# Reordering of the kernel tail: placement of the last output tile's scaling, merging of the batch-2 stores, and the order of a few rounding steps on the Pool and Vector queues

A Trainium2 kernel in raw Bass, reviewed for correctness before it was run.

## The reference

~~~python
import numpy as np
import jax
import jax.numpy as jnp
def _softmax(x, axis=-1):
    return jax.nn.softmax(x, axis=axis)
def _gelu(x):
    return jax.nn.gelu(x, approximate=True)
def _silu(x):
    return jax.nn.silu(x)
def _sigmoid(x):
    return jax.nn.sigmoid(x)
def _layernorm(x, axis=-1, eps=1e-05):
    m = jnp.mean(x, axis=axis, keepdims=True)
    v = jnp.var(x, axis=axis, keepdims=True)
    return (x - m) / jnp.sqrt(v + eps)
def _scatter_add(tgt, idx, src, axis=0):
    return tgt.at[idx].add(src)
def _segment_sum(src, seg, n):
    return jax.ops.segment_sum(src, seg, n)
kernel_name = 'mk_flamingo_gated_d1_seqx_r8_7c5b67'
def setup_inputs(seed: int=0):
    np.random.seed(seed)
    _w = jnp.asarray
    def _rec_inputs():
        import jax
        import jax.numpy as jnp
        _rk = jax.random.key(seed)
        x = 7.22e-05 + 1 * jax.random.normal(jax.random.fold_in(_rk, 1), (4, 256, 256), jnp.float32)
        _lenS = 256 - jax.random.randint(jax.random.fold_in(_rk, 7), (4,), 0, max(1, 256 // 4) + 1, jnp.int32)
        _lenS2 = 256 - jax.random.randint(jax.random.fold_in(_rk, 8), (4,), 0, max(1, 256 // 4) + 1, jnp.int32)
        _ctx_1024P = jax.random.normal(jax.random.fold_in(_rk, 11), (4, 16, 128), jnp.float32)
        _ctx_1024c = jax.random.dirichlet(jax.random.fold_in(_rk, 511), 0.3 * jnp.ones((16,), jnp.float32), (4, 256))
        _ctx_1024t = jnp.einsum('bsk,bkd->bsd', _ctx_1024c, _ctx_1024P)
        _ctx_1024t = _ctx_1024t * jax.lax.rsqrt(jnp.mean(jnp.square(_ctx_1024t)) + 1e-12) * 0.953939
        ctx_1024 = 2.81802e-05 + 1.00001 * (_ctx_1024t + 0.3 * jax.random.normal(jax.random.fold_in(_rk, 611), (4, 256, 128), jnp.float32))
        _g = jax.random.normal(jax.random.fold_in(_rk, 9001), (2, 1), jnp.float32)
        _g = jnp.sign(_g) * jnp.maximum(jnp.abs(_g), 1.0) + (_g == 0) * 1.0
        g_xattn = _g[0]
        g_ffn = _g[1]
        return (x, ctx_1024, g_xattn, g_ffn)
    x, ctx_1024, g_xattn, g_ffn = _rec_inputs()
    def _L0_xattn_setup():
        import jax, jax.numpy as jnp
        import numpy as np
        key = jax.random.key(seed)
        ks = jax.random.split(key, 6)
        B, L, N, C, D = (8, 64, 256, 128, 128)
        return {'teacher_logits': jax.random.normal(ks[0], (B, L, N), dtype=jnp.float32), 'teacher_features': jax.random.normal(ks[1], (B, N, C), dtype=jnp.float32), 'Wq': jax.random.normal(ks[2], (D, C), dtype=jnp.float32) * (1.0 / np.sqrt(C)), 'bq': jnp.zeros((D,), dtype=jnp.float32), 'Wk': jax.random.normal(ks[3], (D, C), dtype=jnp.float32) * (1.0 / np.sqrt(C)), 'bk': jnp.zeros((D,), dtype=jnp.float32)}
    _L0_xattn_all = _L0_xattn_setup()
    _L0_xattn_in = {k: v for k, v in _L0_xattn_all.items() if k in ('Wq', 'bq', 'Wk', 'bk')}
    del _L0_xattn_all
    def _L0_ffn_setup():
        import jax, jax.numpy as jnp
        import numpy as np
        BF16 = jnp.bfloat16
        E4M3 = jnp.float8_e4m3fn
        FEATURES = 256
        HIDDEN = 1024
        B, S = (4, 256)
        def _qdot(x, w, out_dtype=BF16):
            return jnp.dot(x.astype(E4M3), w.astype(E4M3), preferred_element_type=out_dtype)
        key = jax.random.key(seed)
        k1, k2, k3 = jax.random.split(key, 3)
        x = jax.random.normal(k1, (B, S, FEATURES), dtype=BF16)
        w_gating = jax.random.normal(k2, (2, FEATURES, HIDDEN), dtype=jnp.float32) / np.sqrt(FEATURES)
        w_linear = jax.random.normal(k3, (HIDDEN, FEATURES), dtype=jnp.float32) / np.sqrt(HIDDEN)
        return {'x': x, 'w_gating': w_gating, 'w_linear': w_linear}
    _L0_ffn_all = _L0_ffn_setup()
    _L0_ffn_in = {k: v for k, v in _L0_ffn_all.items() if k in ('w_gating', 'w_linear')}
    del _L0_ffn_all
    return {'x': x, 'ctx_1024': ctx_1024, 'g_xattn': g_xattn, 'g_ffn': g_ffn, 'L0_xattn_Wq': _L0_xattn_in['Wq'], 'L0_xattn_bq': _L0_xattn_in['bq'], 'L0_xattn_Wk': _L0_xattn_in['Wk'], 'L0_xattn_bk': _L0_xattn_in['bk'], 'L0_ffn_w_gating': _L0_ffn_in['w_gating'], 'L0_ffn_w_linear': _L0_ffn_in['w_linear']}
def reference(x, ctx_1024, g_xattn, g_ffn, L0_xattn_Wq, L0_xattn_bq, L0_xattn_Wk, L0_xattn_bk, L0_ffn_w_gating, L0_ffn_w_linear):
    import jax
    import jax.numpy as jnp
    def _L0_xattn_ref(teacher_logits, teacher_features, Wq, bq, Wk, bk):
        import jax, jax.numpy as jnp
        import numpy as np
        query = jnp.einsum('bnc,dc->bnd', teacher_features, Wq) + bq
        key = jnp.einsum('bnc,dc->bnd', teacher_features, Wk) + bk
        energy = jnp.einsum('bnd,bmd->bnm', query, key)
        attention = jax.nn.softmax(energy, axis=-1)
        x_m = jnp.einsum('bln,bmn->blm', teacher_logits, attention)
        return x_m
    def _L0_ffn_ref(x, w_gating, w_linear):
        import jax, jax.numpy as jnp
        import numpy as np
        BF16 = jnp.bfloat16
        E4M3 = jnp.float8_e4m3fn
        FEATURES = 256
        HIDDEN = 1024
        B, S = (4, 256)
        def _qdot(x, w, out_dtype=BF16):
            return jnp.dot(x.astype(E4M3), w.astype(E4M3), preferred_element_type=out_dtype)
        ff_gate = _qdot(x, w_gating[0])
        gate_value = jax.nn.gelu(ff_gate)
        ff1 = _qdot(x, w_gating[1])
        activations = gate_value * ff1
        outputs = _qdot(activations, w_linear)
        return outputs
    x = x + jnp.tanh(g_xattn[0]) * _L0_xattn_ref(_layernorm(x, axis=-1), ctx_1024, L0_xattn_Wq, L0_xattn_bq, L0_xattn_Wk, L0_xattn_bk)
    x = x + jnp.tanh(g_ffn[0]) * _L0_ffn_ref(_layernorm(x, axis=-1), L0_ffn_w_gating, L0_ffn_w_linear)
    return x
_drawn_inputs = setup_inputs
def setup_inputs(seed=0):
    import zlib
    import numpy as np
    out = dict(_drawn_inputs(seed))
    spreads = {'L0_xattn_bq': (0.0, 0.1), 'L0_xattn_bk': (0.0, 0.1)}
    factors = {}
    for name, (base, spread) in spreads.items():
        noise = np.random.default_rng([zlib.crc32(name.encode()), seed]).standard_normal(out[name].shape)
        drawn = base * np.exp(spread * noise) if base else spread * noise
        out[name] = jnp.asarray(drawn.astype(out[name].dtype))
    for name, factor in factors.items():
        out[name] = (out[name] * factor).astype(out[name].dtype)
    return out
~~~

## The kernel before

This version passed the check below.

~~~python
from contextlib import ExitStack
import concourse.bass as bass
from concourse import mybir
F32 = mybir.dt.float32
F16 = mybir.dt.float16
BF16 = mybir.dt.bfloat16
FP8 = mybir.dt.float8e4
U16 = mybir.dt.uint16
I32 = mybir.dt.int32
ALU = mybir.AluOpType
ACT = mybir.ActivationFunctionType
AX_X = mybir.AxisListType.X
P = 128
ACT_SCALE = 2.0 ** -8
ROUND_TO_E4M3 = 1.5 * 2.0 ** 30
WL_SLOPE = 2.0 ** 20 - 4
WL_OFFSET = 2.0 ** 14
def flamingo_block(nc, params_ctxT, x, xT, w_gating, w_linear, out):
    B, _, LT, D = x.shape
    KC, L = xT.shape[2], xT.shape[3]
    C = params_ctxT.shape[0]
    NPAR = 2 * C + 4
    NWG, _, _, _, WCOLS = w_gating.shape
    HT = w_linear.shape[1]
    assert L == LT * P and D == KC * P and C == P and 2 * L == 512
    JC = WCOLS // P
    GB = 2
    G = B // GB
    TOK = GB * L
    TT = TOK // P
    NAP = 3
    NAQ = 5
    LAG = 3
    EPS = 1e-5
    WLC = 1
    WARM_UP = 6
    CTX_CUTS = ((0, 1), (1, 2), (2, 4))
    SPLIT = 4
    STEPS = [divmod(n, HT) + (0, GB) for n in range(G * HT - SPLIT)]
    STEPS += [(G - 1, j, i, i + 1) for i in range(GB) for j in range(HT - SPLIT, HT)]
    S = len(STEPS)
    X_AFTER = (3, 6)
    ctx = ExitStack()
    with ctx:
        def sb(name, shape, dt):
            return ctx.enter_context(nc.sbuf_tensor(name, shape, dt))
        def sem(name):
            return ctx.enter_context(nc.semaphore(name))
        par = sb("par", [P, NPAR + B * L], F32)
        wqT, wkT = par[:, 0:P], par[:, P:2 * P]
        bq, bk = par[:, 2 * P:2 * P + 1], par[:, 2 * P + 1:2 * P + 2]
        gates = par[:, 2 * P + 2:2 * P + 4]
        cT = par[:, NPAR:]
        x_sb = sb("x_sb", [P, B, LT, D], F32)
        xT_sb = sb("xT_sb", [P, B, KC, L], F32)
        wg8 = sb("wg8", [P, NWG, KC, 2, WCOLS], FP8)
        wl32 = sb("wl32", [P, HT, D], F32)
        wl_exp = sb("wl_exp", [P, HT, D], F32)
        wl_big = sb("wl_big", [P, HT, D], F32)
        wl_sum = sb("wl_sum", [P, HT, D], F32)
        wl_q = sb("wl_q", [P, HT, D], BF16)
        idle = sb("idle", [P, TOK], BF16)
        table = sb("table", [P, 1], F32)
        ident = sb("ident", [P, P], F32)
        neg_half = sb("neg_half", [P, B, LT], F32)
        tg = sb("tg", [P, 2], F32)
        ntg = sb("ntg", [P, 1], F32)
        yscale = sb("yscale", [P, 1], F32)
        qT = sb("qT", [P, B * L], F32)
        kT = sb("kT", [P, B * L], F32)
        nmax = sb("nmax", [P, B, LT], F32)
        esum = sb("esum", [P, B, LT], F32)
        rsum = sb("rsum", [P, B, LT], F32)
        e = sb("e", [P, B, LT, L], F32)
        attn = sb("attn", [P, B, LT, L], F32)
        attnT = sb("attnT", [P, B, KC, D], F32)
        st1 = sb("st1", [P, B, LT, 6], F32)
        mv1 = sb("mv1", [P, B, LT, 2], F32)
        ve1 = sb("ve1", [P, B, LT], F32)
        r1 = sb("r1", [P, B, LT], F32)
        s1 = sb("s1", [P, B, LT], F32)
        nr1 = sb("nr1", [P, B, LT], F32)
        nms1 = sb("nms1", [P, B, LT], F32)
        xs = sb("xs", [P, B, LT, D], F32)
        x2 = sb("x2", [P, B, LT, D], F32)
        st2 = sb("st2", [P, B, LT, 6], F32)
        mv2 = sb("mv2", [P, B, LT, 2], F32)
        ve2 = sb("ve2", [P, B, LT], F32)
        r2 = sb("r2", [P, B, LT], F32)
        nm2 = sb("nm2", [P, B, LT], F32)
        nmr2 = sb("nmr2", [P, B, LT], F32)
        xh = sb("xh", [P, B, LT, D], F32)
        xq = sb("xq", [P, B // GB, KC, TOK], FP8)
        gl = sb("gl", [P, 2, TOK], BF16)
        ap = sb("ap", [P, NAP, TOK], F16)
        aq = sb("aq", [P, NAQ, TOK], F16)
        ys = sb("ys", [P, B, LT, D], F32)
        yo = sb("yo", [P, B, LT, D], F32)
        bank = [ctx.enter_context(nc.psum_tensor(f"bank{i}", [P, 512], F32)) for i in range(8)]
        def halves(t):
            return t[:, :].rearrange("p (a c) -> p a c", a=2)
        q_b = [bank[0], bank[1]]
        k_b = [bank[7], bank[5]]
        enrg = bank[2:6]
        turn_b = [bank[6], bank[1]]
        pv_b = [bank[7], bank[0]]
        gate_b = bank[2:4]
        up_b = bank[4:6]
        y_b = [bank[0:2], bank[6:8]]
        x2_b = [bank[6], bank[1], bank[6], bank[7]]
        s_ctx = [sem(f"s_ctx{c}") for c in range(len(CTX_CUTS))]
        s_x = [sem(f"s_x{b}") for b in range(B)]
        s_xT = [sem(f"s_xT{b}") for b in range(B)]
        s_wg = [sem(f"s_wg{c}") for c in range(NWG)]
        s_wl = [sem(f"s_wl{h}") for h in range(2)]
        ident_zero = sem("ident_zero")
        ident_ready = sem("ident_ready")
        consts_ready = sem("consts_ready")
        gates_ready = sem("gates_ready")
        yscale_ready = sem("yscale_ready")
        idle_ready = sem("idle_ready")
        ntg_ready = sem("ntg_ready")
        q_done = sem("q_done")
        k_done = sem("k_done")
        q_ready = sem("q_ready")
        k_ready = sem("k_ready")
        energy_done = sem("energy_done")
        max_ready = sem("max_ready")
        exp_ready = sem("exp_ready")
        rsum_ready = sem("rsum_ready")
        attn_ready = sem("attn_ready")
        pool_attn_ready = sem("pool_attn_ready")
        attn_turned = sem("attn_turned")
        attnT_ready = sem("attnT_ready")
        pv_done = sem("pv_done")
        st1_ready = sem("st1_ready")
        mv1_ready = sem("mv1_ready")
        ve1_ready = sem("ve1_ready")
        r1_ready = sem("r1_ready")
        nr1_ready = sem("nr1_ready")
        s1_ready = sem("s1_ready")
        nms1_ready = sem("nms1_ready")
        xs_ready = sem("xs_ready")
        act_xs_ready = sem("act_xs_ready")
        x2_ready = sem("x2_ready")
        st2_ready = sem("st2_ready")
        mv2_ready = sem("mv2_ready")
        ve2_ready = sem("ve2_ready")
        wl_exp_ready = sem("wl_exp_ready")
        wl_big_ready = sem("wl_big_ready")
        wl_sum_ready = sem("wl_sum_ready")
        wl_q_ready = sem("wl_q_ready")
        r2_ready = sem("r2_ready")
        nm2_ready = sem("nm2_ready")
        nmr2_ready = sem("nmr2_ready")
        xh_ready = sem("xh_ready")
        act_xh_ready = sem("act_xh_ready")
        xh_turned = sem("xh_turned")
        xq_ready = sem("xq_ready")
        gate_done = sem("gate_done")
        up_done = sem("up_done")
        gelu_ready = sem("gelu_ready")
        prod_ready = sem("prod_ready")
        aq_ready = sem("aq_ready")
        ffn2_done = sem("ffn2_done")
        scaled_ready = sem("scaled_ready")
        pool_y_ready = sem("pool_y_ready")
        y_ready = sem("y_ready")
        s_out = sem("s_out")
        def last_step(b):
            return max(s for s, (g, _, i0, i1) in enumerate(STEPS) if GB * g + i0 <= b < GB * g + i1)
        block = ctx.enter_context(nc.Block())
        @block.sync
        def _(sp):
            for c, (b0, b1) in enumerate(CTX_CUTS):
                cols = slice(NPAR + b0 * L if b0 else 0, NPAR + b1 * L)
                sp.dma_start(par[:, cols], params_ctxT[:, cols]).then_inc(s_ctx[c], 16)
            for b in range(B):
                sp.dma_start(x_sb[:, b], x[b]).then_inc(s_x[b], 16)
            def load_w_linear(h):
                half = slice(h * HT // 2, (h + 1) * HT // 2)
                sp.dma_start(wl32[:, half], w_linear[:, half]).then_inc(s_wl[h], 16)
            load_w_linear(0)
            for b in range(B):
                sp.dma_start(xT_sb[:, b], xT[b]).then_inc(s_xT[b], 16)
            load_w_linear(1)
            for k in range(GB * LT):
                b, t = divmod(k, LT)
                sp.wait_ge(pool_y_ready, k + 1)
                sp.dma_start(out[b, :, t], yo[:, b, t]).then_inc(s_out, 16)
            sp.wait_ge(pool_y_ready, GB * LT + 1)
            sp.dma_start(out[2, :, 1], yo[:, 2, 1]).then_inc(s_out, 16)
            sp.wait_ge(y_ready, 1)
            sp.dma_start(out[2, :, 0], yo[:, 2, 0]).then_inc(s_out, 16)
            for t in range(LT):
                sp.wait_ge(y_ready, t + 2)
                sp.dma_start(out[3, :, t], yo[:, 3, t]).then_inc(s_out, 16)
            sp.wait_ge(s_out, 16 * B * LT)
        @block.gpsimd
        def _(pool):
            nc.gpsimd.memset(neg_half[:, :, :], -0.5).then_inc(consts_ready, 1)
            nc.gpsimd.memset(ident[:, :], 0.0).then_inc(ident_zero, 1)
            pool.wait_ge(ident_zero, 1)
            nc.gpsimd.affine_select(out=ident[:, :], in_=ident[:, :], compare_op=ALU.not_equal, fill=1.0,
                                    base=0, pattern=[[-1, P]], channel_multiplier=1).then_inc(ident_ready, 1)
            def load_w_gating(c):
                pool.dma_start(wg8[:, c], w_gating[c]).then_inc(s_wg[c], 16)
            def shift_x(b):
                pool.wait_ge(nms1_ready, 1)
                for t in range(LT):
                    nc.gpsimd.tensor_scalar(xs[:, b, t], x_sb[:, b, t], 1.0, nms1[:, b, t:t + 1], ALU.mult,
                                            ALU.add).then_inc(xs_ready, 1)
            def scales1():
                pool.wait_ge(mv1_ready, LT * B)
                nc.gpsimd.tensor_scalar(ve1[:, :, :], mv1[:, :, :, 1], EPS, None, ALU.add).then_inc(ve1_ready, 1)
                pool.wait_ge(ve1_ready, 1)
                nc.gpsimd.tensor_tensor(r1[:, :, :], ve1[:, :, :], neg_half[:, :, :], ALU.pow).then_inc(r1_ready, 1)
                pool.wait_ge(r1_ready, 1)
                pool.wait_ge(ntg_ready, 1)
                nc.gpsimd.tensor_scalar(nr1[:, :, :], r1[:, :, :], ntg[:, 0:1], None, ALU.mult).then_inc(nr1_ready, 1)
                nc.gpsimd.tensor_scalar(s1[:, :, :], r1[:, :, :], tg[:, 0:1], None, ALU.mult).then_inc(s1_ready, 1)
                pool.wait_ge(nr1_ready, 1)
                nc.gpsimd.tensor_tensor(nms1[:, :, :], nr1[:, :, :], mv1[:, :, :, 0], ALU.mult).then_inc(nms1_ready, 1)
            def rstd2(b):
                pool.wait_ge(ve2_ready, b + 1)
                nc.gpsimd.tensor_tensor(r2[:, b], ve2[:, b], neg_half[:, 0], ALU.pow).then_inc(r2_ready, 1)
                if b >= 2:
                    pool.wait_ge(r2_ready, b + 1)
                    pool.wait_ge(nm2_ready, b - 1)
                    nc.gpsimd.tensor_tensor(nmr2[:, b], nm2[:, b], r2[:, b], ALU.mult).then_inc(nmr2_ready, 1)
            def normalise(b):
                pool.wait_ge(rsum_ready, b + 1)
                for t in range(LT):
                    nc.gpsimd.tensor_scalar(attn[:, b, t], e[:, b, t], rsum[:, b, t:t + 1], 1.0, ALU.mult,
                                            ALU.mult).then_inc(pool_attn_ready, 1)
            def add_residual(k):
                b, t = divmod(k, LT)
                pool.wait_ge(scaled_ready, b + 1)
                nc.gpsimd.tensor_tensor(yo[:, b, t], ys[:, b, t], x2[:, b, t], ALU.add).then_inc(pool_y_ready, 1)
            def wl_tile(t, c):
                return t[:, c * WLC:(c + 1) * WLC].rearrange("p j d -> p (j d)")
            def wl_constant(c):
                pool.wait_ge(wl_exp_ready, 2 * c * WLC // HT + 1)
                nc.gpsimd.tensor_scalar(wl_tile(wl_big, c), wl_tile(wl_exp, c), WL_SLOPE, WL_OFFSET, ALU.mult,
                                        ALU.add).then_inc(wl_big_ready, 1)
            def wl_up(c):
                pool.wait_ge(wl_big_ready, c + 1)
                nc.gpsimd.tensor_tensor(wl_tile(wl_sum, c), wl_tile(wl_big, c), wl_tile(wl32, c),
                                        ALU.add).then_inc(wl_sum_ready, 1)
            def wl_down(c):
                pool.wait_ge(wl_sum_ready, c + 1)
                nc.gpsimd.tensor_tensor(wl_tile(wl_q, c), wl_tile(wl_sum, c), wl_tile(wl_big, c),
                                        ALU.subtract).then_inc(wl_q_ready, 1)
            def round_wl(c):
                wl_constant(c)
                wl_up(c)
                wl_down(c)
            pool.wait_ge(s_ctx[1], 16)
            for c in range(NWG):
                load_w_gating(c)
            pool.wait_ge(consts_ready, 1)
            scales1()
            shift_x(0)
            shift_x(1)
            wl_constant(0)
            normalise(B - 1)
            wl_up(0)
            rstd2(0)
            wl_down(0)
            wl_constant(1)
            rstd2(1)
            wl_up(1)
            wl_down(1)
            round_wl(2)
            rstd2(2)
            round_wl(3)
            round_wl(4)
            rstd2(3)
            for c in range(5, HT // WLC):
                round_wl(c)
            for k in range(LT * GB):
                add_residual(k)
            pool.wait_ge(scaled_ready, GB + 1)
            nc.gpsimd.tensor_tensor(yo[:, 2, 1], ys[:, 2, 1], x2[:, 2, 1], ALU.add).then_inc(pool_y_ready, 1)
        @block.scalar
        def _(act):
            act.wait_ge(s_ctx[0], 16)
            nc.scalar.activation(tg[:, :], gates, ACT.Tanh).then_inc(gates_ready, 1)
            def q_out(b):
                act.wait_ge(q_done, b + 1)
                nc.scalar.activation(qT[:, b * L:(b + 1) * L], q_b[b % 2][:, 0:L], ACT.Identity,
                                     bias=bq).then_inc(q_ready, 1)
            def k_out(b):
                act.wait_ge(k_done, b + 1)
                nc.scalar.activation(kT[:, b * L:(b + 1) * L], k_b[b % 2][:, 0:L], ACT.Identity,
                                     bias=bk).then_inc(k_ready, 1)
            def exps(b):
                act.wait_ge(max_ready, b + 1)
                for t in range(LT):
                    nc.scalar.activation(e[:, b, t], halves(enrg[b])[:, t], ACT.Exp,
                                         bias=nmax[:, b, t:t + 1],
                                         accum_out=esum[:, b, t:t + 1]).then_inc(exp_ready, 1)
            def attn_out(b):
                act.wait_ge(attn_turned, b + 1)
                nc.scalar.copy(attnT[:, b].rearrange("p k d -> p (k d)"), turn_b[b % 2][:, :]).then_inc(attnT_ready, 1)
            def shift_x(b):
                act.wait_ge(nms1_ready, 1)
                for t in range(LT):
                    nc.scalar.activation(xs[:, b, t], x_sb[:, b, t], ACT.Identity,
                                         bias=nms1[:, b, t:t + 1]).then_inc(act_xs_ready, 1)
            def norm2(b):
                act.wait_ge(nmr2_ready, b - 1)
                for t in range(LT):
                    nc.scalar.activation(xh[:, b, t], x2[:, b, t], ACT.Identity, bias=nmr2[:, b, t:t + 1],
                                         scale=r2[:, b, t:t + 1]).then_inc(act_xh_ready, 1)
            def xq_out(b):
                act.wait_ge(xh_turned, b + 1)
                g, o = b // GB, (b % GB) * L
                nc.scalar.activation(xq[:, g, :, o:o + L], halves(x2_b[b]), ACT.Copy,
                                     saturate=False).then_inc(xq_ready, 1)
            def gelu(s):
                _, _, i0, i1 = STEPS[s]
                toks = slice(i0 * L, i1 * L)
                act.wait_ge(gate_done, s + 1)
                if s >= 2:
                    act.wait_ge(prod_ready, s - 1)
                nc.scalar.activation(gl[:, s % 2, toks], gate_b[s % 2][:, toks],
                                     ACT.Gelu_apprx_tanh).then_inc(gelu_ready, 1)
            def scale_out(b):
                g, i = divmod(b, GB)
                act.wait_ge(ffn2_done, last_step(b) + 1)
                if b == 0:
                    act.wait_ge(yscale_ready, 1)
                nc.scalar.activation(ys[:, b].rearrange("p t d -> p (t d)"), y_b[g][i][:, :], ACT.Copy,
                                     scale=yscale[:, 0:1]).then_inc(scaled_ready, 1)
            q_out(0)
            k_out(0)
            q_out(1)
            k_out(1)
            q_out(2)
            k_out(2)
            exps(0)
            q_out(3)
            k_out(3)
            exps(1)
            attn_out(0)
            exps(2)
            exps(3)
            attn_out(1)
            attn_out(2)
            nc.scalar.activation(table[:, :], tg[:, 0:1], ACT.Gelu_apprx_tanh)
            shift_x(2)
            attn_out(3)
            shift_x(3)
            xq_out(0)
            xq_out(1)
            for s in range(S):
                if s == S - 1:
                    act.wait_ge(ffn2_done, last_step(2) + 1)
                    nc.scalar.activation(ys[:, 2, 1], halves(y_b[1][0])[:, 1], ACT.Copy,
                                         scale=yscale[:, 0:1]).then_inc(scaled_ready, 1)
                gelu(s)
                if s == X_AFTER[0] - 2:
                    norm2(2)
                if s == X_AFTER[1] - 2:
                    norm2(3)
                if s == X_AFTER[0]:
                    xq_out(2)
                if s == X_AFTER[1]:
                    xq_out(3)
                if s == HT + LAG:
                    scale_out(0)
                if s == HT + LAG + 1:
                    scale_out(1)
        @block.vector
        def _(dve):
            def stats1(b):
                dve.wait_ge(s_x[b], 16)
                for t in range(LT):
                    nc.vector.bn_stats(st1[:, b, t], x_sb[:, b, t]).then_inc(st1_ready, 1)
                for t in range(LT):
                    dve.wait_ge(st1_ready, LT * b + t + 1)
                    nc.vector.bn_aggr(mv1[:, b, t], st1[:, b, t]).then_inc(mv1_ready, 1)
            def row_max(b):
                dve.wait_ge(energy_done, b + 1)
                nc.vector.tensor_reduce(nmax[:, b], halves(enrg[b]), AX_X, ALU.max,
                                        negate=True).then_inc(max_ready, 1)
            def invert_sum(b):
                dve.wait_ge(exp_ready, LT * (b + 1))
                nc.vector.reciprocal(rsum[:, b], esum[:, b]).then_inc(rsum_ready, 1)
            def normalise(b):
                invert_sum(b)
                dve.wait_ge(rsum_ready, b + 1)
                for t in range(LT):
                    nc.vector.tensor_scalar(attn[:, b, t], e[:, b, t], rsum[:, b, t:t + 1], None,
                                            ALU.mult).then_inc(attn_ready, 1)
            def add_attention(b):
                dve.wait_ge(pv_done, b + 1)
                dve.wait_ge(s1_ready, 1)
                if b < 2:
                    dve.wait_ge(xs_ready, LT * (b + 1))
                else:
                    dve.wait_ge(act_xs_ready, LT * (b - 1))
                for t in range(LT):
                    nc.vector.scalar_tensor_tensor(x2[:, b, t], halves(pv_b[b % 2])[:, t], s1[:, b, t:t + 1], xs[:, b, t],
                                                   ALU.mult, ALU.add).then_inc(x2_ready, 1)
            def stats2(b, t):
                dve.wait_ge(x2_ready, LT * b + t + 1)
                nc.vector.bn_stats(st2[:, b, t], x2[:, b, t]).then_inc(st2_ready, 1)
            def moments2(b):
                for t in range(LT):
                    dve.wait_ge(st2_ready, LT * b + t + 1)
                    nc.vector.bn_aggr(mv2[:, b, t], st2[:, b, t]).then_inc(mv2_ready, 1)
                dve.wait_ge(mv2_ready, LT * (b + 1))
                nc.vector.tensor_scalar(ve2[:, b], mv2[:, b, :, 1], EPS, None, ALU.add).then_inc(ve2_ready, 1)
                if b >= 2:
                    nc.vector.tensor_scalar(nm2[:, b], mv2[:, b, :, 0], -1.0, None, ALU.mult).then_inc(nm2_ready, 1)
            def norm2(b):
                dve.wait_ge(r2_ready, b + 1)
                for t in range(LT):
                    nc.vector.tensor_scalar(xh[:, b, t], x2[:, b, t], mv2[:, b, t, 0:1], r2[:, b, t:t + 1],
                                            ALU.subtract, ALU.mult).then_inc(xh_ready, 1)
            def wl_exponents(h):
                dve.wait_ge(s_wl[h], 16)
                half = slice(h * HT // 2, (h + 1) * HT // 2)
                nc.vector.tensor_scalar(wl_exp[:, half].bitcast(I32), wl32[:, half].bitcast(I32), 0x7F800000, None,
                                        ALU.bitwise_and).then_inc(wl_exp_ready, 1)
            def product(s):
                _, _, i0, i1 = STEPS[s]
                toks = slice(i0 * L, i1 * L)
                dve.wait_ge(up_done, s + 1)
                dve.wait_ge(gelu_ready, s + 1)
                if s >= NAP:
                    dve.wait_ge(aq_ready, s - NAP + 1)
                nc.vector.scalar_tensor_tensor(ap[:, s % NAP, toks], up_b[s % 2][:, toks], ACT_SCALE,
                                               gl[:, s % 2, toks], ALU.mult, ALU.mult).then_inc(prod_ready, 1)
            def round_product(s):
                _, _, i0, i1 = STEPS[s]
                toks = slice(i0 * L, i1 * L)
                dve.wait_ge(prod_ready, s + 1)
                if s >= NAQ:
                    dve.wait_ge(ffn2_done, s - NAQ + 1)
                nc.vector.tensor_scalar(aq[:, s % NAQ, toks].bitcast(U16), ap[:, s % NAP, toks].bitcast(U16),
                                        ROUND_TO_E4M3, ROUND_TO_E4M3, ALU.add, ALU.subtract).then_inc(aq_ready, 1)
            def finish(b, t):
                g, i = divmod(b, GB)
                dve.wait_ge(ffn2_done, last_step(b) + 1)
                nc.vector.scalar_tensor_tensor(yo[:, b, t], halves(y_b[g][i])[:, t], yscale[:, 0:1],
                                               x2[:, b, t], ALU.mult, ALU.add).then_inc(y_ready, 1)
            nc.vector.memset(idle[:, :], 0.0).then_inc(idle_ready, 1)
            dve.wait_ge(gates_ready, 1)
            nc.vector.tensor_scalar(ntg[:, :], tg[:, 0:1], -1.0, None, ALU.mult).then_inc(ntg_ready, 1)
            nc.vector.tensor_scalar(yscale[:, :], tg[:, 1:2], 1.0 / ACT_SCALE, None, ALU.mult).then_inc(yscale_ready, 1)
            for b in range(B - 1):
                stats1(b)
            row_max(0)
            stats1(B - 1)
            row_max(1)
            normalise(0)
            wl_exponents(0)
            row_max(2)
            normalise(1)
            row_max(3)
            normalise(2)
            wl_exponents(1)
            invert_sum(B - 1)
            for b in range(2):
                add_attention(b)
                stats2(b, 0)
                stats2(b, 1)
                moments2(b)
            norm2(0)
            norm2(1)
            add_attention(2)
            stats2(2, 0)
            stats2(2, 1)
            moments2(2)
            add_attention(3)
            dve.wait_ge(yscale_ready, 1)
            for s in range(S):
                product(s)
                if s >= 1:
                    round_product(s - 1)
                if s == 1:
                    stats2(B - 1, 0)
                    stats2(B - 1, 1)
                if s == 2:
                    moments2(B - 1)
            round_product(S - 1)
            dve.wait_ge(scaled_ready, GB + 1)
            finish(2, 0)
            finish(3, 0)
            finish(3, 1)
        @block.tensor
        def _(pe):
            pe.wait_ge(idle_ready, 1)
            for i in range(WARM_UP):
                nc.tensor.matmul(turn_b[0][:, :], idle[:, 0:P], idle[:, :], start=True, stop=True)
            def project_q(b):
                pe.wait_ge(s_ctx[min(b, len(CTX_CUTS) - 1)], 16)
                if b >= 2:
                    pe.wait_ge(q_ready, b - 1)
                nc.tensor.matmul(q_b[b % 2][:, 0:L], wqT, cT[:, b * L:(b + 1) * L], start=True,
                                 stop=True).then_inc(q_done, 1)
            def project_k(b):
                if b >= 2:
                    pe.wait_ge(k_ready, b - 1)
                nc.tensor.matmul(k_b[b % 2][:, 0:L], wkT, cT[:, b * L:(b + 1) * L], start=True,
                                 stop=True).then_inc(k_done, 1)
            def energy(b):
                pe.wait_ge(q_ready, b + 1)
                pe.wait_ge(k_ready, b + 1)
                for t in range(LT):
                    m = b * L + t * P
                    mm = nc.tensor.matmul(halves(enrg[b])[:, t], qT[:, m:m + P], kT[:, b * L:(b + 1) * L],
                                          start=True, stop=True)
                mm.then_inc(energy_done, 1)
            def turn(to, src):
                for k in range(KC):
                    for t in range(LT):
                        mm = nc.tensor.transpose(halves(to)[:, k, t * P:(t + 1) * P],
                                                 src[:, t, k * P:(k + 1) * P], ident[:, :])
                return mm
            def turn_attention(b):
                if b == 0:
                    pe.wait_ge(ident_ready, 1)
                if b < B - 1:
                    pe.wait_ge(attn_ready, LT * (b + 1))
                else:
                    pe.wait_ge(pool_attn_ready, LT)
                if b >= 2:
                    pe.wait_ge(attnT_ready, b - 1)
                if b == 1:
                    pe.wait_ge(q_ready, B)
                turn(turn_b[b % 2], attn[:, b]).then_inc(attn_turned, 1)
            def attend(b, tiles=range(LT)):
                pe.wait_ge(attnT_ready, b + 1)
                pe.wait_ge(s_xT[b], 16)
                if b < 2:
                    pe.wait_ge(q_ready if b else k_ready, 3)
                if b >= 2:
                    pe.wait_ge(x2_ready, LT * (b - 1))
                for t in tiles:
                    for k in range(KC):
                        mm = nc.tensor.matmul(halves(pv_b[b % 2])[:, t], xT_sb[:, b, k, t * P:(t + 1) * P],
                                              attnT[:, b, k], start=(k == 0), stop=(k == KC - 1))
                if t == LT - 1:
                    mm.then_inc(pv_done, 1)
            def turn_x2(b):
                if b < 2:
                    pe.wait_ge(xh_ready, LT * (b + 1))
                else:
                    pe.wait_ge(act_xh_ready, LT * (b - 1))
                if b < 2:
                    pe.wait_ge(attnT_ready, B - 1 + b)
                elif b == 2:
                    pe.wait_ge(xq_ready, 1)
                else:
                    pe.wait_ge(x2_ready, LT * 3)
                turn(x2_b[b], xh[:, b]).then_inc(xh_turned, 1)
            def ffn1(s):
                g, j, i0, i1 = STEPS[s]
                toks = slice(i0 * L, i1 * L)
                if j == 0:
                    pe.wait_ge(xq_ready, GB * (g + 1))
                if s == 0:
                    pe.wait_ge(exp_ready, LT * B)
                if g == 0 and j % JC == 0:
                    pe.wait_ge(s_wg[j // JC], 16)
                c, o = j // JC, (j % JC) * P
                if s >= 2:
                    pe.wait_ge(gelu_ready, s - 1)
                for k in range(KC):
                    mm = nc.tensor.matmul(gate_b[s % 2][:, toks], wg8[:, c, k, 0, o:o + P], xq[:, g, k, toks],
                                          start=(k == 0), stop=(k == KC - 1))
                mm.then_inc(gate_done, 1)
                if s >= 2:
                    pe.wait_ge(prod_ready, s - 1)
                for k in range(KC):
                    mm = nc.tensor.matmul(up_b[s % 2][:, toks], wg8[:, c, k, 1, o:o + P], xq[:, g, k, toks],
                                          start=(k == 0), stop=(k == KC - 1))
                mm.then_inc(up_done, 1)
            def ffn2(s):
                g, j, i0, i1 = STEPS[s]
                pe.wait_ge(aq_ready, s + 1)
                if g == 0 and j % WLC == 0:
                    pe.wait_ge(wl_q_ready, j // WLC + 1)
                if s == 0:
                    pe.wait_ge(x2_ready, LT * B)
                    pe.wait_ge(xq_ready, 2)
                if s == HT:
                    pe.wait_ge(xq_ready, B)
                for i, t in ((i, t) for i in range(i0, i1) for t in range(LT)):
                    m = (i * LT + t) * P
                    mm = nc.tensor.matmul(halves(y_b[g][i])[:, t], aq[:, s % NAQ, m:m + P], wl_q[:, j],
                                          start=(j == 0 and t == 0), stop=(j == HT - 1), skip_group_check=True)
                mm.then_inc(ffn2_done, 1)
            project_q(0)
            project_k(0)
            project_q(1)
            project_k(1)
            energy(0)
            project_q(2)
            project_k(2)
            energy(1)
            project_q(3)
            project_k(3)
            energy(2)
            turn_attention(0)
            energy(3)
            attend(0, [0])
            turn_attention(1)
            attend(0, [1])
            turn_attention(2)
            attend(1)
            turn_attention(3)
            attend(2)
            attend(3, [0])
            turn_x2(0)
            turn_x2(1)
            attend(3, [1])
            for s in range(S):
                ffn1(s)
                if s >= LAG:
                    ffn2(s - LAG)
                if s == X_AFTER[0]:
                    turn_x2(2)
                if s == X_AFTER[1]:
                    turn_x2(3)
            for s in range(S - LAG, S):
                ffn2(s)
def kernel(x, ctx_1024, g_xattn, g_ffn, L0_xattn_Wq, L0_xattn_bq, L0_xattn_Wk, L0_xattn_bk,
           L0_ffn_w_gating, L0_ffn_w_linear):
    import numpy as np
    import concourse.bacc as bacc
    from concourse.bass_utils import run_bass_kernel_spmd
    x, ctx_1024, g_xattn, g_ffn, wq, bq, wk, bk, wg, wl = (
        np.asarray(a) for a in (x, ctx_1024, g_xattn, g_ffn, L0_xattn_Wq, L0_xattn_bq, L0_xattn_Wk, L0_xattn_bk,
                                L0_ffn_w_gating, L0_ffn_w_linear))
    B, L, D = x.shape
    C = ctx_1024.shape[2]
    H = wg.shape[2]
    NWG = 4
    cols = [wq.T, wk.T, bq[:, None], bk[:, None], np.broadcast_to(g_xattn[None, :], (P, 1)),
            np.broadcast_to(g_ffn[None, :], (P, 1))]
    arrays = {
        "params_ctxT": np.concatenate(cols + [ctx_1024.transpose(2, 0, 1).reshape(C, B * L)], axis=1),
        "x": x.reshape(B, L // P, P, D).transpose(0, 2, 1, 3),
        "xT": x.transpose(0, 2, 1).reshape(B, D // P, P, L).transpose(0, 2, 1, 3),
        "w_gating": wg.reshape(2, D // P, P, NWG, H // NWG).transpose(3, 2, 1, 0, 4),
        "w_linear": wl.reshape(H // P, P, D).transpose(1, 0, 2),
    }
    arrays = {k: np.ascontiguousarray(v) for k, v in arrays.items()}
    nc = bacc.Bacc("TRN2", target_bir_lowering=False, num_devices=1)
    args = [nc.dram_tensor(k, v.shape, mybir.dt.from_np(v.dtype), kind="ExternalInput").ap()
            for k, v in arrays.items()]
    out = nc.dram_tensor("out", (B, P, L // P, D), F32, kind="ExternalOutput").ap()
    flamingo_block(nc, *args, out)
    r = run_bass_kernel_spmd(nc, [arrays], core_ids=[0])
    y = r.results[0]["out"]
    return y.transpose(0, 2, 1, 3).reshape(B, L, D)
~~~

## The change

The change shortens the end of the kernel. Batch 2's two output tiles leave in one DMA instead of two, and the ScalarE scaling of `ys[:, 2, 1]` moves from ahead of the last gelu to behind the gelu work, so the last gelu no longer queues behind it. VectorE rounds the next-to-last product before it forms the last one, so PE gets that operand earlier. On Pool, `rstd2(3)` is issued ahead of `wl_down(4)` so that the last batch's normalisation scale is ready sooner.

~~~diff
--- before.py
+++ after.py
@@ -188,15 +188,14 @@
                 b, t = divmod(k, LT)
                 sp.wait_ge(pool_y_ready, k + 1)
                 sp.dma_start(out[b, :, t], yo[:, b, t]).then_inc(s_out, 16)
             sp.wait_ge(pool_y_ready, GB * LT + 1)
-            sp.dma_start(out[2, :, 1], yo[:, 2, 1]).then_inc(s_out, 16)
             sp.wait_ge(y_ready, 1)
-            sp.dma_start(out[2, :, 0], yo[:, 2, 0]).then_inc(s_out, 16)
+            sp.dma_start(out[2], yo[:, 2]).then_inc(s_out, 16)
             for t in range(LT):
                 sp.wait_ge(y_ready, t + 2)
                 sp.dma_start(out[3, :, t], yo[:, 3, t]).then_inc(s_out, 16)
-            sp.wait_ge(s_out, 16 * B * LT)
+            sp.wait_ge(s_out, 16 * (GB * LT + 1 + LT))
         @block.gpsimd
         def _(pool):
             nc.gpsimd.memset(neg_half[:, :, :], -0.5).then_inc(consts_ready, 1)
             nc.gpsimd.memset(ident[:, :], 0.0).then_inc(ident_zero, 1)
@@ -273,10 +272,12 @@
             wl_down(1)
             round_wl(2)
             rstd2(2)
             round_wl(3)
-            round_wl(4)
+            wl_constant(4)
+            wl_up(4)
             rstd2(3)
+            wl_down(4)
             for c in range(5, HT // WLC):
                 round_wl(c)
             for k in range(LT * GB):
                 add_residual(k)
@@ -354,12 +355,8 @@
             shift_x(3)
             xq_out(0)
             xq_out(1)
             for s in range(S):
-                if s == S - 1:
-                    act.wait_ge(ffn2_done, last_step(2) + 1)
-                    nc.scalar.activation(ys[:, 2, 1], halves(y_b[1][0])[:, 1], ACT.Copy,
-                                         scale=yscale[:, 0:1]).then_inc(scaled_ready, 1)
                 gelu(s)
                 if s == X_AFTER[0] - 2:
                     norm2(2)
                 if s == X_AFTER[1] - 2:
@@ -371,8 +368,11 @@
                 if s == HT + LAG:
                     scale_out(0)
                 if s == HT + LAG + 1:
                     scale_out(1)
+                act.wait_ge(ffn2_done, last_step(2) + 1)
+                nc.scalar.activation(ys[:, 2, 1], halves(y_b[1][0])[:, 1], ACT.Copy,
+                                     scale=yscale[:, 0:1]).then_inc(scaled_ready, 1)
         @block.vector
         def _(dve):
             def stats1(b):
                 dve.wait_ge(s_x[b], 16)
@@ -477,10 +477,12 @@
             moments2(2)
             add_attention(3)
             dve.wait_ge(yscale_ready, 1)
             for s in range(S):
+                if s == S - 1:
+                    round_product(s - 1)
                 product(s)
-                if s >= 1:
+                if 1 <= s < S - 1:
                     round_product(s - 1)
                 if s == 1:
                     stats2(B - 1, 0)
                     stats2(B - 1, 1)
~~~

## The check

The check is the build for the chip, then a run in the instruction-level simulator with its race detector on. The run must end, and the outputs must be finite and agree with the reference within bounds. The ways it can end:

A. it passes
B. a data race: two accesses to the same memory (SBUF, PSUM or DRAM) that nothing orders, a PSUM bank conflict among them
C. a semaphore race: a wait that different increments can meet, or an increment or clear that is not ordered with a wait and can change what the wait sees
D. deadlock or hang: instructions wait on each other for ever, whether the build finds the cycle, the simulator stops, or the run times out
E. NaN or inf turns up in an output or on the way
F. wrong values: finite, but they differ from the reference by more than the check allows
G. a read of memory that was never written or still holds another tile's data, or an access out of bounds
H. the build refuses the kernel: no space, an operand or instruction that the hardware rules do not allow, or a check of the builder such as low-precision accumulation
I. the chip stops the program with an error

## The review, before the run

Constants: HT = 8, G = 2, GB = 2, SPLIT = 4, so STEPS has 12 full steps and 8 half steps, and S = 20. Batch 2 (g = 1, i = 0) last appears at s = 15, so `last_step(2) + 1` is 16.

**ScalarE tail (least trusted).** The removed code was guarded by `if s == S - 1:`. The added `act.wait_ge(ffn2_done, last_step(2) + 1)` and its activation have no guard. They are indented level with `if s == HT + LAG + 1:`, so they belong to the body of `for s in range(S)`. They are therefore emitted in all 20 trips, the first directly after `gelu(0)`.

Trace of that trip, queue by queue:
- ACT runs `gelu(0)`, which takes gelu_ready to 1, and then waits for ffn2_done >= 16.
- PE runs `ffn1(0)` and `ffn1(1)`. `ffn1(2)` needs gelu_ready >= 1 and prod_ready >= 1, and both arrive. `ffn1(3)` needs `pe.wait_ge(gelu_ready, s - 1)`, which is 2, so PE stops there.
- The first `ffn2` is issued at s = LAG = 3, behind `ffn1(3)`. ffn2_done is still 0.
- DVE finishes `product(0)` and then stops in `product(1)` at gelu_ready >= 2. `stats2(3)` and `moments2(3)` are behind it.
- Pool reaches `rstd2(3)` and needs ve2_ready >= 4, which only that `moments2(3)` supplies.
- SP waits for pool_y_ready >= 1.

ACT needs 16 `ffn2` completions before it can issue `gelu(1)`, and PE needs `gelu(1)` before its first `ffn2`. No other instruction increments gelu_ready or ffn2_done, so the cycle is closed. Python does not reject the code, and each instruction is legal on its own, so the fault shows when the simulator has no runnable queue.

If that wait could pass, scaled_ready would also be wrong. ACT would raise it 22 times instead of 3, and `add_residual(0)`, which waits for `b + 1` = 1, would be released before `scale_out(0)`. The hang comes first.

**Stores.** `out[2]` and `yo[:, 2]` are both [128, LT, D]. SP waits for pool_y_ready >= 5 (Pool's tile t = 1) and y_ready >= 1 (`finish(2, 0)`) before issuing, so both halves would be covered. There are 4 + 1 + 2 = 7 output DMAs, and the final wait is 16 * (4 + 1 + 2) = 112. Safe.

**DVE reorder.** `round_product(18)` moves ahead of `product(19)`. It needs prod_ready >= 19, given by `product(18)`, and ffn2_done >= 14. PE can reach that count: `ffn2(13)` sits at s = 16 and needs only `aq` of step 13. `product(19)` uses ap slot 1, last used by step 16, and needs aq_ready >= 17. The guards `1 <= s < S - 1` and `s == S - 1` together emit each rounding once, with `round_product(S - 1)` after the loop. Safe.

**Pool reorder.** `wl_down(4)` now follows `rstd2(3)`. wl_q_ready still rises in order c = 0 to 7. `rstd2(3)` depends on `moments2(3)` at DVE s = 2, while `ffn2(4)` is first needed at PE s = 7. That adds no cycle of its own. Buffers `wl_big`, `wl_sum` and `wl_q` have a separate slice per c. Safe.

**PSUM.** `y_b[1][0]` is bank 6. DVE's `finish(2, 0)` reads it behind `scaled_ready >= 3`, which with the intended single execution orders it after ACT's read. PE's writes to that bank end at ffn2_done = 16. With the scaling after the loop there would be no conflict.

**Numerics and uninitialised reads.** No arithmetic, dtype or layout changed. Before the stall every read follows its writer exactly as in the passing version.

Chances: A 2%, B 1%, C 1%, D 94%, E 0.5%, F 0.5%, G 0.5%, H 0.5%, I 0%.

Forecast: D

## The result

The version deadlocked.

~~~text
DeadlockException: Deadlock detected!
simulate(): machine quiescent with 23 timeline(s) still parked — deadlock:
  core 0 I-152: parked on SemWait { wait: SyncWait { sync_type: semaphore, id: 149, ant_name: Some("ve2_ready"), wait_mode: sem_ge_imm, wait_value: Some(4), wait_reg: None }, receive_overhead_ns: 35 }
  core 0 I-154: parked on DeviceAcquire { device: Engine { engine: Pool, component: WAIT_STAGE }, role: OTHER, parts: DeviceParts { mask: 65535, mode: 0 } }
  core 0 I-240: parked on SemWait { wait: SyncWait { sync_type: semaphore, id: 166, ant_name: Some("ffn2_done"), wait_mode: sem_ge_imm, wait_value: Some(16), wait_reg: None }, receive_overhead_ns: 8 }
  core 0 I-242: parked on DeviceAcquire { device: Engine { engine: Activation, component: WAIT_STAGE }, role: OTHER, parts: DeviceParts { mask: 65535, mode: 0 } }
  core 0 I-244: parked on DeviceAcquire { device: Engine { engine: Activation, component: WAIT_STAGE }, role: OTHER, parts: DeviceParts { mask: 65535, mode: 0 } }
  core 0 I-245: parked on DeviceAcquire { device: Engine { engine: Activation, component: WAIT_STAGE }, role: OTHER, parts: DeviceParts { mask: 65535, mode: 0 } }
  core 0 I-247: parked on DeviceAcquire { device: Engine { engine: Activation, component: WAIT_STAGE }, role: OTHER, parts: DeviceParts { mask: 65535, mode: 0 } }
  core 0 I-249: parked on DeviceAcquire { device: Engine { engine: Activation, component: WAIT_STAGE }, role: OTHER, parts: DeviceParts { mask: 65535, mode: 0 } }
  core 0 I-476: parked on SemWait { wait: SyncWait { sync_type: semaphore, id: 163, ant_name: Some("gelu_ready"), wait_mode: sem_ge_imm, wait_value: Some(2), wait_reg: None }, receive_overhead_ns: 7 }
  core 0 I-478: parked on DeviceAcquire { device: Engine { engine: DVE, component: WAIT_STAGE }, role: OTHER, parts: DeviceParts { mask: 65535, mode: 0 } }
  core 0 I-480: parked on DeviceAcquire { device: Engine { engine: DVE, component: WAIT_STAGE }, role: OTHER, parts: DeviceParts { mask: 65535, mode: 0 } }
  core 0 I-482: parked on DeviceAcquire { device: Engine { engine: DVE, component: WAIT_STAGE }, role: OTHER, parts: DeviceParts { mask: 65535, mode: 0 } }
  core 0 I-484: parked on DeviceAcquire { device: Engine { engine: DVE, component: WAIT_STAGE }, role: OTHER, parts: DeviceParts { mask: 65535, mode: 0 } }
  core 0 I-66: parked on SemWait { wait: SyncWait { sync_type: semaphore, id: 168, ant_name: Some("pool_y_ready"), wait_mode: sem_ge_imm, wait_value: Some(1), wait_reg: None }, receive_overhead_ns: 0 }
[cut]
~~~

## The repair

A later version passed the same check. Against the failing version:

~~~diff
--- before.py
+++ after.py
@@ -369,9 +369,9 @@
                     scale_out(0)
                 if s == HT + LAG + 1:
                     scale_out(1)
-                act.wait_ge(ffn2_done, last_step(2) + 1)
-                nc.scalar.activation(ys[:, 2, 1], halves(y_b[1][0])[:, 1], ACT.Copy,
-                                     scale=yscale[:, 0:1]).then_inc(scaled_ready, 1)
+            act.wait_ge(ffn2_done, last_step(2) + 1)
+            nc.scalar.activation(ys[:, 2, 1], halves(y_b[1][0])[:, 1], ACT.Copy,
+                                 scale=yscale[:, 0:1]).then_inc(scaled_ready, 1)
         @block.vector
         def _(dve):
             def stats1(b):
~~~

## Why

**The fault.** The change takes the scaling of `ys[:, 2, 1]` out of `if s == S - 1:` and re-adds it without a guard. It is indented level with `if s == HT + LAG + 1:`, inside ScalarE's `for s in range(S)`. The wait `act.wait_ge(ffn2_done, last_step(2) + 1)` and its activation are therefore emitted in all 20 trips. Batch 2's last step is 15, so each wait asks for 16.

**Code order on each queue.**
- ScalarE, trip 0: `gelu(0)`, then the added wait for `ffn2_done` >= 16, then `gelu(1)` in trip 1.
- PE: `ffn1(0)`, `ffn1(1)`, `ffn1(2)`, `ffn1(3)`, then `ffn2(0)`, because LAG = 3.
- VectorE: `product(0)`, `product(1)`, then `round_product(0)`, and later `moments2(B - 1)` in trip 2.

**How it closes.** `gelu(0)` raises `gelu_ready` to 1 and ScalarE then waits for 16. `ffn1(3)` needs `gelu_ready` >= 2 and stands in front of `ffn2(0)`, so `ffn2_done` stays at 0. A second path closes too: `ffn2(0)` needs `aq_ready` >= 1, but `round_product(0)` stands behind `product(1)`, which also needs `gelu_ready` >= 2. The missing `gelu(1)` is behind ScalarE's wait.

**The message.**
- I-240 waits for `ffn2_done` at 16, and the next printed lines are held at the Activation wait stage. `scale_out(0)` and `scale_out(1)` ask for 8, so on ScalarE 16 means the added wait. All 20 trips share that value; `gelu_ready` not having reached 2 places it in trip 0.
- I-476 waits for `gelu_ready` at 2, followed by lines at the DVE wait stage. On VectorE that value belongs to `product(1)`.
- I-152 waits for `ve2_ready` at 4, which is Pool's `rstd2(3)`. It depends on `moments2(3)`, queued behind `product(1)`.
- I-66 waits for `pool_y_ready` at 1, which is SP's first store.

The last, I-66, is a victim, not a member of the cycle.

**The repair.** It dedents the same three lines out of the loop. The wait is then met after `gelu(19)`, once. PE reaches `ffn2(15)`, the sixteenth, in trip 18, and nothing that leads there needs work behind the wait. `scaled_ready` is raised three times again, as the waits for `GB + 1` expect. This cures the cause: the cycle is gone and no wait was weakened.

These three lines are the whole difference between the failing and the passing version. The merged `out[2]` store, the new final count for `s_out`, the moved `wl_down(4)` and the VectorE rounding order all stay in the passing version, so they have nothing to do with the hang.

**Not settled.** The listing is cut after 14 of 23 timelines and no printed line names PE, so its stop at `ffn1(3)` rests on the code. Whether the extra activations would also have upset `scaled_ready` was never reached.

## On a chip

The kernel would be expected to hang on a chip too: the cycle is in the semaphore waits themselves, and the Trainium skill's "Debugging Trainium Hangs" page names an unsatisfiable set of semaphore waits as a cause of hangs, which end in an execution timeout. The "PSUM — Partial Sum Buffer" page makes ScalarE's queue strict FIFO, so `gelu(1)` could not pass the wait. No chip run is shown.

## The review in hindsight

The review was right, and the deciding step was to read the indentation of the added lines: "The added `act.wait_ge(ffn2_done, last_step(2) + 1)` and its activation have no guard." It then walked trip 0 queue by queue with numbers. `gelu_ready` stops at 1, `ffn1(3)` wants 2, and the first `ffn2` is behind it.

The printed waits match that walk: ScalarE at `ffn2_done` 16, `gelu_ready` 2, Pool at `ve2_ready` 4 and SP at `pool_y_ready` 1. It also cleared the merged store, the VectorE order and the Pool order, and the passing version keeps all three.

It left out one closing edge. `round_product(0)`, which `ffn2(0)` needs, is itself behind `product(1)`, so PE could not have run `ffn2(0)` even if it had not been held at `ffn1(3)`. This does not affect the verdict.

## What to carry to other kernels

When a tail operation is moved to the end of an unrolled Python loop, check from its indentation whether it is emitted once or in every trip. Then take the first trip in which it is emitted and ask whether the count it waits for can be reached by work that does not sit behind it. A wait for a late total, such as 16 completed steps, placed in trip 0 of the queue that feeds those steps cannot be met while any of those steps needs work that the same queue issues after the wait. In a deadlock listing, separate the waits that form the cycle from queues that are merely starved by it.
